# A change to a kernel

A Trainium2 kernel in raw Bass. Each change is traced through the code before it is run; then its result is given, and at the end why.

## The inputs

From the reference program:

~~~python
kernel_name = 'mk_seq_preln_d1_jaxref_r4_a7e169'
~~~

The reference program's inputs, by name, type and shape:

~~~text
L0_attn_x: float32 [4, 512, 512]
L0_attn_w_qkv: float32 [512, 1536]
L0_attn_w_out: float32 [512, 512]
L0_attn_ln_scale: float32 [32]
L0_attn_ln_bias: float32 [32]
L0_ffn_gate_weight: float32 [16, 512]
L0_ffn_expert_bias: float32 [16]
L0_ffn_gate_proj: float32 [16, 256, 512]
L0_ffn_up_proj: float32 [16, 256, 512]
L0_ffn_down_proj: float32 [16, 512, 256]
L0_ffn_shared_gate: float32 [256, 512]
L0_ffn_shared_up: float32 [256, 512]
L0_ffn_shared_down: float32 [512, 256]
~~~

## The kernel

This version passes the check below. Parts that the changes do not touch are left out, as marked.

~~~python
from contextlib import ExitStack
import numpy as np
import concourse.bass as bass
from concourse import mybir
F32 = mybir.dt.float32
F16 = mybir.dt.float16
I32 = mybir.dt.int32
ALU = mybir.AluOpType
ACT = mybir.ActivationFunctionType
AX_X = mybir.AxisListType.X
P = 128
B, N, E = 4, 512, 512
H, D = 16, 32
HG = P // D
NG = H // HG
T = B * N
MB = N // P
EC = E // P
NX, TOPK, NGR, GTOP = 16, 4, 4, 2
GSZ = NX // NGR
FF = 256
FC = FF // P
ROUTE_SCALE = 2.5
# ... lines 24 to 30 stand in the diff
NEG = 1.0e30
class Tile:
    def __init__(self, r, lo):
        self.r, self.lo, self.par = r, lo, lo % 2
    def at(self, d=0):
        return self.lo + d if self.r is None else self.r * 2 + (self.lo + d)
    def plus(self, d):
        return Tile(self.r, self.lo + d)
    def uses(self, d=0):
        return self.lo // 2 + 1 + d if self.r is None else self.r + (self.lo // 2 + 1 + d)
    def is_(self, n):
# ... lines 42 to 47 stand in the diff
        step(Tile(r, lo + 1))
def constants():
    c = {}
    inv = (1.0 / np.float32(10000.0) ** (np.arange(0, D, 2, dtype=np.float32) / np.float32(D))).astype(np.float32)
    t = np.arange(N, dtype=np.float32)[:, None] * inv[None, :]
    cos, sin = np.cos(t).astype(np.float32), np.sin(t).astype(np.float32)
    lay = lambda a: a.reshape(MB, P, D).transpose(1, 0, 2)
# ... lines 55 to 60 stand in the diff
    e = np.arange(NX)
    c["tie16"] = np.tile((e[None, :] < e[:, None]).reshape(1, NX * NX), (P, 1))
    g = np.arange(NGR)
    c["tie4"] = np.tile((g[None, :] < g[:, None]).reshape(1, NGR * NGR), (P, 1))
    c["iota"] = np.tile(np.arange(NCOL)[None, :], (P, 1))
    col = np.arange(NCOL).reshape(CH, P).T
    c["col_piece"] = col % JB
    c["col_onehot"] = (col // JB)[:, :, None] == e[None, None, :]
# ... lines 69 to 93 stand in the diff
        qT = over([NG, N])
        kT = over([NG, N])
# ... lines 96 to 101 stand in the diff
        gwT = sb("gwT", [P, EC, NX])
        ebias = sb("ebias", [P, NX])
        onehot = sb("onehot", [P, TB, TOPK, NX])
        cw = sb("cw", [P, TB, TOPK])
# ... lines 106 to 113 stand in the diff
        tile_hot = sb("tile_hot", [P, CH, RT])
        d16, d16i, d2 = sb("d16", [P, 2, NX]), sb("d16i", [P, 2, NX], I32), sb("d2", [P, 3, CH])
        sl = sb("sl", [P, TB, TOPK])
        att = ExitStack()
        sa = lambda n, s, d=F32: att.enter_context(nc.sbuf_tensor(n, s, d))
        xin = sa("xin", [P, MB, E])
        xres = sa("xres", [P, MB, E])
        vtok = sa("vtok", [P, MB, E])
# ... lines 122 to 124 left out
        s_p4 = sa("s_p4", [P, 2, HG, N])
        st = sa("st", [P, MB, 6])
        mv = sa("mv", [P, MB, 2])
# ... lines 128 to 133 stand in the diff
        sc, bi, mb, rank, ws = (sa(n, [P, MB, NX]) for n in ("sc", "bi", "mb", "rank", "ws"))
        sel = sa("sel", [P, MB, NX])
        gp = sa("gp", [P, 8, MB * NGR * 2])
# ... lines 137 to 142 left out
        ra = s_p4[:].rearrange("p a b n -> p (a b n)")[:, 0:MB * TOPK * P // 2].bitcast(F16).rearrange(
            "p (i r) -> p i r", i=MB * TOPK)
        rb = s_p4[:].rearrange("p a b n -> p (a b n)")[:, 1024:1024 + MB * TOPK * NCOL // 2].bitcast(F16).rearrange(
            "p (i c) -> p i c", i=MB * TOPK)
# ... lines 147 to 168 stand in the diff
        xT_ps, xT_sb, qkv_ps = sem("xT_ps"), sem("xT_sb"), sem("qkv_ps")
        rope_parts, rotated, mean_ready, centred, squares, hvar, hstd, hrstd, qkn_ready = map(sem, (
            "rope_parts", "rotated", "mean_ready", "centred", "squares", "hvar", "hstd", "hrstd", "qkn_ready"))
        v_sb, qkT_ps, qkT_sb = sem("v_sb"), sem("qkT_ps"), sem("qkT_sb")
        scores_ps, sq_done, p4_done, p4_masked, pv_done, att_done = map(sem, (
            "scores_ps", "sq_done", "p4_done", "p4_masked", "pv_done", "att_done"))
        proj_ps, x1_ready, var2, std2, xn2_ready = map(sem, ("proj_ps", "x1_ready", "var2", "std2", "xn2_ready"))
        x2T_ps, x2T_sb, logits_ps, scores_sig, sel_ready, pos_ps, ab_ready, tab_ps = map(sem, (
# ... lines 177 to 203 stand in the diff
            for k, v in cst.items():
                sp.dma_start(C[k][:], v).then_inc(consts_in, 16)
            for j in range(HG):
                if j < 2:
                    sp.dma_start(ln_s[64 * j:64 * j + 64, :], ln_scale[64 * j:64 * j + 64, :]).then_inc(consts_in, 16)
                else:
                    sp.dma_start(ln_b[64 * j - 128:64 * j - 64, :], ln_bias[64 * j - 128:64 * j - 64, :]).then_inc(consts_in, 16)
            sp.dma_start(gwT[:], gate_w).then_inc(consts_in, 16)
            sp.dma_start(ebias[:], expert_bias).then_inc(consts_in, 16)
# ... lines 213 to 279 stand in the diff
        def _(pe):
            pe.wait_ge(consts_in, 16 * NCST)
            pe.wait_ge(memset_done, 1)
            with pe.Fori(0, B) as b:
                for m in range(MB):
# ... lines 285 to 287 left out
                    for c in range(EC):
                        mm = pe.transpose(quad(bank[4 + m % 2])[:, c], xin[:, m, c * P:c * P + P], ident)
                    mm.then_inc(xT_ps, 1)
                pe.wait_ge(wqkv_in, 16)
                def qk_transposes(m):
# ... lines 293 to 295 left out
                    for w in range(2):
                        for g in range(NG):
                            mm = pe.transpose(quad(bank[6 + w])[:, g], qkn[:, w * E + g * P:w * E + g * P + P], ident)
                        mm.then_inc(qkT_ps, 1)
                for m in range(MB):
                    pe.wait_ge(xT_sb, b * MB + (m + 1))
                    for w in range(3):
                        if m:
                            pe.wait_ge(*((rope_parts, b * MB + m) if w < 2 else (v_sb, b * MB + m)))
                        for c in range(EC):
                            mm = pe.matmul(bank[w][:], xnT[:, c, m * P:m * P + P], wqkv[:, c, w * E:w * E + E],
                                           start=(c == 0), stop=(c == EC - 1))
                        mm.then_inc(qkv_ps, 1)
# ... lines 309 to 313 left out
                for i in range(NG * MB + 1):
                    if i < NG * MB:
                        g, kb = divmod(i, MB)
                        for j in range(HG):
                            if i:
                                pe.wait_ge(sq_done, b * (NG * MB * HG) + (HG * (i - 1) + j + 1))
# ... lines 320 to 322 left out
                    if i:
                        g, kb = divmod(i - 1, MB)
                        if kb == 0 and g:
                            pe.wait_ge(att_done, b * NG + g)
                        for j in range(HG):
                            pe.wait_ge(p4_masked, b * (NG * MB * HG) + (HG * (i - 1) + j + 1))
# ... lines 329 to 332 left out
                            mm = pe.matmul(bank[7][r, P * kb:N], ones[:, 0:D], p4,
                                           start=(kb == 0), stop=(kb == MB - 1), skip_group_check=True)
                        mm.then_inc(pv_done, 1)
                pe.wait_ge(wout_in, 16)
                pe.wait_ge(att_done, b * NG + NG)
                for m in range(MB):
                    for g in range(NG):
                        mm = pe.matmul(bank[m][:], attT[:, g, m * P:m * P + P], wout[:, g, :],
                                       start=(g == 0), stop=(g == NG - 1))
                    mm.then_inc(proj_ps, 1)
                def logits(m):
                    pe.wait_ge(x2T_sb, b * MB + (m + 1))
                    for c in range(EC):
                        mm = pe.matmul(bank[6][:, m * NX:m * NX + NX], x2T[:, m % 2, c, :], gwT[:, c, :],
                                       start=(c == 0), stop=(c == EC - 1))
                    return mm
                for m in range(MB):
                    pe.wait_ge(xn2_ready, b * MB + (m + 1))
                    if m >= 2:
                        pe.wait_ge(x2T_sb, b * MB + (m - 1))
                    for c in range(EC):
                        mm = pe.transpose(quad(bank[4 + m % 2])[:, c], xn2[:, m, c * P:c * P + P], ident)
                    mm.then_inc(x2T_ps, 1)
# ... lines 356 to 359 left out
                for m in range(MB):
                    o = bank[7][:, m * NX:m * NX + NX]
                    pe.matmul(o, C["before"][:], sel[:, m, :], start=True, stop=False)
                    mm = pe.matmul(o, ones[:], seen[:, m, :], start=False, stop=True)
                mm.then_inc(pos_ps, 1)
                pe.wait_ge(ab_ready, b + 1)
                for h in range(CH):
                    for i in range(MB * TOPK):
                        mm = pe.matmul(bank[6][:, h * P:h * P + P], rb[:, i, h * P:h * P + P], ra[:, i, :],
                                       start=(i == 0), stop=(i == MB * TOPK - 1))
                mm.then_inc(tab_ps, 1)
            pe.wait_ge(sel_ready, B + 1)
# ... lines 372 to 420 stand in the diff
            for h in range(CH):
# ... lines 422 to 440 stand in the diff
                for m in range(MB):
                    act.wait_ge(xT_ps, b * MB + (m + 1))
                    act.activation(xnT[:, :, m * P:m * P + P], quad(bank[4 + m % 2]), ACT.Copy).then_inc(xT_sb, 1)
                def qkT(m):
                    for w, dst in enumerate((qT, kT)):
                        act.wait_ge(qkT_ps, b * (2 * MB) + (2 * m + w + 1))
                        act.activation(dst[:, :, m * P:m * P + P], quad(bank[6 + w]), ACT.Identity,
                                       bias=ln_b[:, 0:1], scale=ln_s[:, 0:1]).then_inc(qkT_sb, 1)
                for m in range(MB):
                    act.wait_ge(qkv_ps, b * (3 * MB) + (3 * m + 3))
                    act.activation(vtok[:, m, :], bank[2][:], ACT.Copy).then_inc(v_sb, 1)
# ... lines 452 to 454 left out
                    act.activation(hs[:, 1, :], hs[:, 0, :], ACT.Sqrt, bias=eps[:, 0:1], scale=1.0 / D).then_inc(hstd, 1)
# ... lines 456 to 458 left out
                for i in range(NG * MB):
                    kb = i % MB
                    for j in range(HG):
                        n = HG * i + j
                        act.wait_ge(scores_ps, b * (NG * MB * HG) + (n + 1))
# ... lines 464 to 471 stand in the diff
                act.wait_ge(logits_ps, b + 1)
                act.activation(sc[:].rearrange("p m e -> p (m e)"), bank[6][:, 0:MB * NX], ACT.Sigmoid).then_inc(scores_sig, 1)
            def copy_T(t):
                k = t.par
# ... lines 476 to 504 stand in the diff
                for m in range(MB):
                    pool.wait_ge(rope_parts, b * MB + (m + 1))
                    pool.tensor_tensor(t1[:], t1[:], t2[:], ALU.add).then_inc(rotated, 1)
                    pool.wait_ge(mean_ready, b * MB + (m + 1))
                    pool.tensor_tensor(heads(t1[:]), heads(t1[:]), per_head(hs[:, 0, :]), ALU.subtract).then_inc(centred, 1)
# ... lines 510 to 512 left out
                    pool.tensor_tensor(heads(qkn[:]), heads(t1[:]), per_head(hs[:, 2, :]), ALU.mult).then_inc(qkn_ready, 1)
                for n in range(NG * MB * HG):
                    pool.wait_ge(p4_done, b * (NG * MB * HG) + (n + 1))
                    d = s_p4[:, (n // HG) % 2, n % HG, 0:P]
                    pool.tensor_tensor(d, d, C["causal"][:], ALU.mult).then_inc(p4_masked, 1)
            def step(t):
                k = t.par
                if not t.below(2):
# ... lines 521 to 551 stand in the diff
            dve.wait_ge(memset_done, 1)
            heads = lambda a: a.rearrange("p (h d) -> p h d", d=D)
# ... lines 554 to 560 left out
            def normed(dst, src, ready):
                dve.reciprocal(sd[:], sd[:])
                dve.drain()
# ... lines 564 to 569 stand in the diff
                    norm_stats(m, xin, var1 if m == MB - 1 else None)
                dve.wait_ge(std1, b + 1)
                normed(xin, xin, xn_ready)
                for m in range(MB):
# ... lines 574 to 577 left out
                    for w in range(2):
                        ps, a1, a2 = heads(bank[w][:]), heads(t1[:, w * E:w * E + E]), heads(t2[:, w * E:w * E + E])
                        dve.tensor_tensor(a1, ps, cos, ALU.mult)
                        for h in range(2):
                            lo, hi = h * D // 2, (1 - h) * D // 2
# ... lines 583 to 588 left out
                    dve.tensor_scalar(hs[:, 0, :], hs[:, 0, :], 1.0 / D, None, ALU.mult).then_inc(mean_ready, 1)
                    dve.wait_ge(squares, b * MB + (m + 1))
                    dve.tensor_reduce(hs[:, 0, :], heads(t2[:]), AX_X, ALU.add).then_inc(hvar, 1)
                    dve.wait_ge(hstd, b * MB + (m + 1))
                    dve.reciprocal(hs[:, 2, :], hs[:, 1, :]).then_inc(hrstd, 1)
                def finish(g):
                    dve.wait_ge(pv_done, b * (NG * MB) + (g * MB + MB))
                    dve.reciprocal(rec, bank[7][:])
                    dve.drain()
                    dve.tensor_tensor(attT[:, g, :], bank[6][:], rec, ALU.mult).then_inc(att_done, 1)
                for i in range(NG * MB):
                    kb = i % MB
                    if i >= 2:
                        dve.wait_ge(pv_done, b * (NG * MB) + (i - 1))
                    for j in range(HG):
# ... lines 604 to 609 stand in the diff
                dve.wait_ge(xres_in, b * 16 + 16)
                for m in range(MB):
                    dve.wait_ge(proj_ps, b * MB + (m + 1))
                    dve.tensor_tensor(xres[:, m, :], xres[:, m, :], bank[m][:], ALU.add).then_inc(x1_ready, 1)
                dve.drain()
                for m in range(MB):
# ... lines 616 to 621 stand in the diff
                dve.tensor_tensor(bi[:], sc[:], ebias[:].unsqueeze(1).to_broadcast([P, MB, NX]), ALU.add)
                dve.drain()
# ... lines 624 to 628 left out
                mx = gp[:, 0, 0:n2].rearrange("p (g two) -> p g two", two=2)
# ... lines 630 to 666 left out
                ranks(rank[:], mb[:], NX, C["tie16"][:])
                dve.tensor_scalar(sel[:], rank[:], float(TOPK), None, ALU.is_lt)
# ... lines 669 to 675 stand in the diff
                dve.drain()
                dve.tensor_scalar(tmp4[:, 0:MB], tmp4[:, 0:MB], 1e-20, None, ALU.add)
# ... lines 678 to 726 left out
            nt, base = d16[:, 0, :], d16[:, 1, :]
# ... lines 728 to 753 left out
            dve.tensor_scalar(d2[:, 0, :], d2[:, 0, :], -1.0, None, ALU.add)
            dve.drain()
# ... lines 756 to 812 stand in the diff
    a = {k.replace("L0_", ""): np.asarray(v) for k, v in inputs.items()}
    put = np.ascontiguousarray
# ... lines 815 to 821 stand in the diff
        "w_out": put(a["attn_w_out"].reshape(EC, P, E).transpose(1, 0, 2)),
        "ln_scale": put(np.tile(a["attn_ln_scale"], HG)[:, None]),
# ... lines 824 to 831 stand in the diff
    dram = lambda n, v: nc.dram_tensor(n, v.shape, F32, kind="ExternalInput").ap()
    aps = {k: dram(k, v) for k, v in arrays.items()}
    cst = {k: dram("const_" + k, v) for k, v in consts.items()}
    out = nc.dram_tensor("out", (B, N, E), F32, kind="ExternalOutput").ap()
    build(nc, cst=cst, out=out, **aps)
# ... lines 837 to 839 left out
~~~

## The check

Each version is built for the chip and then run in the instruction-level simulator with its race detector on. The run must end, and the outputs must be finite and agree with the reference within bounds. A version can fail by a data race, a semaphore race, a deadlock, NaN or inf, wrong values, a read of memory that it has not written, or a refusal by the build. The simulator fills memory that was never written with NaN and refuses most reads of bytes that still belong to an earlier tile.

## Change 1, to the kernel above

~~~diff
--- before.py
+++ after.py
@@ -24,7 +24,12 @@
 EPS = 1e-5
 TB = T // P
 RT = T * TOPK // P + NX
-NT = TB + RT
+NT = RT + TB
+XS, WS = 1024.0, 256.0
+HMAX = 4096.0
+NC6 = EC + FC
+HC = NC6 // 2
+PIECE = HC * E // 2
 JB = T // P
 NCOL = NX * JB
 CH = NCOL // P
@@ -42,6 +47,8 @@
         return self.r is None and self.lo == n
     def below(self, n):
         return self.r is None and self.lo < n
+    def shared(self):
+        return self.lo >= RT
 def tile_pairs(eng, lo, hi, step):
     with eng.Fori(0, (hi - lo) // 2) as r:
         step(Tile(r, lo))
@@ -55,6 +62,7 @@
     c["rope_cos"] = lay(np.concatenate([cos, cos], 1))
     c["rope_sin"] = lay(np.concatenate([-sin, sin], 1))
     c["ident"] = np.eye(P)
+    c["ident16"] = np.eye(P)
     i = np.arange(P)
     c["causal"] = i[:, None] <= i[None, :]
     c["before"] = i[:, None] < i[None, :]
@@ -69,25 +77,30 @@
     c["col_id"] = np.repeat((col // JB + 1)[:, :, None], P, 2)
     c["token"] = np.arange(T).reshape(TB, P).T
     return {k: np.ascontiguousarray(v.reshape(P, -1).astype(np.float32)) for k, v in c.items()}
-def build(nc, x, w_qkv, w_out, ln_scale, ln_bias, gate_w, expert_bias, w_gu, w_dn, cst, out):
+def build(nc, x, w_qkv, w_out, ln_scale, ln_bias, gate_w, expert_bias, w_experts, cst, out):
     ctx = ExitStack()
     with ctx:
         sb = lambda n, s, d=F32: ctx.enter_context(nc.sbuf_tensor(n, s, d))
         sem = lambda n: ctx.enter_context(nc.semaphore(n))
         x1_dram = nc.dram_tensor("x1_scratch", [TB, P, E], F32, kind="Internal").ap()
-        xn_dram = nc.dram_tensor("xn_scratch", [T, E], F32, kind="Internal").ap()
-        y_dram = nc.dram_tensor("y_scratch", [NT * P, E], F32, kind="Internal").ap()
+        xn_dram = nc.dram_tensor("xn_scratch", [T, 2 * E], F16, kind="Internal").ap()
+        w16_dram = nc.dram_tensor("w16_scratch", [(NX + 1) * P, 2, NC6, E], F16, kind="Internal").ap()
+        y_dram = nc.dram_tensor("y_scratch", [RT * P, E], F32, kind="Internal").ap()
         EW = EC * 2 * FF
         arena = sb("arena", [P, (NX + 1) * EW])
-        EARLY = 9
-        top = [EARLY * EW]
+        EARLY = 6
+        SPLIT = 3
+        stage = arena[:, EARLY * EW:EARLY * EW + 2 * HC * E].rearrange("p (j n) -> p j n", j=2)
+        halves = arena[:, EARLY * EW + 2 * HC * E:EARLY * EW + 4 * HC * E].bitcast(F16).rearrange(
+            "p (j h n) -> p j h n", j=2, h=2)
+        top = [(EARLY + SPLIT) * EW]
         def over(shape):
             n = int(np.prod(shape))
             a = arena[:, top[0]:top[0] + n]
             top[0] += n
             assert top[0] <= (NX + 1) * EW
             return a.rearrange("p (a b) -> p a b", a=shape[0]) if len(shape) == 2 else a
-        gu = arena[:].rearrange("p (e c n) -> p e c n", e=NX + 1, c=EC)
+        gu = arena[:].bitcast(F16).rearrange("p (e h c n) -> p e h c n", e=NX + 1, h=2, c=EC)
         wqkv = over([EC, 3 * E])
         wout = over([EC, E])
         xnT = over([EC, N])
@@ -96,6 +109,7 @@
         s_sq = over([HG, N])
         C = {k: sb("c_" + k, [P, v.shape[1]]) for k, v in cst.items()}
         ident = C["ident"][:]
+        ident16 = sb("ident16", [P, P], F16)
         ln_s, ln_b = sb("ln_s", [P, 1]), sb("ln_b", [P, 1])
         eps = sb("eps", [P, 1])
         ones = sb("ones", [P, P])
@@ -106,8 +120,8 @@
         pos = sb("pos", [P, TB, TOPK])
         slot_tab = sb("slot_tab", [P, CH, P])
         seen = sb("seen", [P, MB + 1, NX])
-        row_id = sb("row_id", [P, NT], I32)
-        expert_id = sb("expert_id", [P, NT], I32)
+        row_id = sb("row_id", [P, RT], I32)
+        expert_id = sb("expert_id", [P, RT], I32)
         slot_id = sb("slot_id", [P, TB, TOPK], I32)
         oh4 = sb("oh4", [P, MB * TOPK * NX])
         tmp4 = sb("tmp4", [P, MB])
@@ -128,6 +142,7 @@
         sd = sa("sd", [P, MB])
         hs = sa("hs", [P, 3, 2 * H])
         rec = t2[:, 0:N]
+        xn16 = vtok[:].rearrange("p m e -> p (m e)").bitcast(F16).rearrange("p (m h e) -> p m h e", m=MB, h=2)
         xn2 = xin
         attT = xnT
         x2T = t1[:].rearrange("p (k c n) -> p k c n", k=2, c=EC)
@@ -147,22 +162,28 @@
         att.close()
         moe = ExitStack()
         sm = lambda n, s, d=F32: moe.enter_context(nc.sbuf_tensor(n, s, d))
-        xg = sm("xg", [P, 2, E])
+        xg = sm("xg", [P, 2, 2 * EC, P], F16)
         gidx = sm("gidx", [P, 2], I32)
-        xgT = sm("xgT", [P, 2, EC, P])
-        wd = sm("wd", [P, 2, FC, E])
+        xgT = sm("xgT", [P, 2, 2 * EC, P], F16)
+        wd = sm("wd", [P, 2, 2, FC, E], F16)
         sg = sm("sg", [P, 2, FF])
         hh = sm("hh", [P, 2, FF])
-        hT = sm("hT", [P, 2, FC, P])
+        h16 = sm("h16", [P, 2, 2, FF], F16)
+        hsc = sm("hsc", [P, 2, 4])
+        hT = sm("hT", [P, 2, 2 * FC, P], F16)
         yy = sm("yy", [P, 2, E])
-        fin = sm("fin", [P, 2, 2, E])
+        x1r = sm("x1r", [P, 2, E])
         gath = sm("gath", [P, 2, TOPK, E])
         cidx = sm("cidx", [P, 2, TOPK], I32)
-        ccw = sm("ccw", [P, 2, TOPK])
         moe.close()
         bank = [ctx.enter_context(nc.psum_tensor(f"bank{i}", [P, 512], F32)) for i in range(8)]
         quad = lambda bk: bk[:].rearrange("p (c n) -> p c n", c=4)
-        consts_in, wqkv_in, wout_in, early_in, late_in = map(sem, ("consts_in", "wqkv_in", "wout_in", "early_in", "late_in"))
+        oct16 = lambda bk: bk[:].bitcast(F16).rearrange("p (c n) -> p c n", c=8)
+        consts_in, wqkv_in, wout_in, experts_in = map(sem, ("consts_in", "wqkv_in", "wout_in", "experts_in"))
+        stage_in = [sem("stage_in0"), sem("stage_in1")]
+        halves_out = [sem("halves_out0"), sem("halves_out1")]
+        hi_done, lo_done, xhi_done, xn16_ready, hsc_ready = map(sem, (
+            "hi_done", "lo_done", "xhi_done", "xn16_ready", "hsc_ready"))
         xin_in, xres_in, x1_out, xn2_out = map(sem, ("xin_in", "xres_in", "x1_out", "xn2_out"))
         memset_done = sem("memset_done")
         var1, std1, xn_ready = sem("var1"), sem("std1"), sem("xn_ready")
@@ -177,27 +198,30 @@
             "x2T_ps", "x2T_sb", "logits_ps", "scores_sig", "sel_ready", "pos_ps", "ab_ready", "tab_ps"))
         count_ps, tiles_known, ids_ps, ids_ready, slots_ready = map(sem, (
             "count_ps", "tiles_known", "ids_ps", "ids_ready", "slots_ready"))
-        shared_ids, chain = sem("shared_ids"), sem("chain")
+        chain = sem("chain")
         xg_in = [sem("xg_in0"), sem("xg_in1")]
+        rows_in = [sem("rows_in0"), sem("rows_in1")]
         wd_in = [sem("wd_in0"), sem("wd_in1")]
         y_out = [sem("y_out0"), sem("y_out1")]
         gT_ps, gT_sb, gu_ps, silu_done, h_ready, hT_ps, hT_sb, y_ps, y_sb = map(sem, (
             "gT_ps", "gT_sb", "gu_ps", "silu_done", "h_ready", "hT_ps", "hT_sb", "y_ps", "y_sb"))
-        fin_in = [sem("fin_in0"), sem("fin_in1")]
+        x1r_in = [sem("x1r_in0"), sem("x1r_in1")]
         gath_in = [sem("gath_in0"), sem("gath_in1")]
         fin_out = [sem("fin_out0"), sem("fin_out1")]
-        ccw_ready, fin_ready = sem("ccw_ready"), sem("fin_ready")
+        fin_ready = sem("fin_ready")
         NCST = len(cst) + 6
         block = ctx.enter_context(nc.Block())
-        def over_tiles(eng, step, first_routed=lambda: None):
+        def over_tiles(step):
             for t in range(3):
                 step(Tile(None, t))
-            tile_pairs(eng, 3, TB - 1, step)
-            step(Tile(None, TB - 1))
-            first_routed()
-            step(Tile(None, TB))
-            tile_pairs(eng, TB + 1, NT - 1, step)
+            yield 3, RT - 1
+            step(Tile(None, RT - 1))
+            step(Tile(None, RT))
+            yield RT + 1, NT - 1
             step(Tile(None, NT - 1))
+        def all_tiles(eng, step):
+            for lo, hi in over_tiles(step):
+                tile_pairs(eng, lo, hi, step)
         @block.sync
         def _(sp):
             sp.dma_start(xin[:], x[0]).then_inc(xin_in, 16)
@@ -213,67 +237,89 @@
             sp.dma_start(wqkv, w_qkv).then_inc(wqkv_in, 16)
             sp.dma_start(xres[:], x[0]).then_inc(xres_in, 16)
             sp.dma_start(wout, w_out).then_inc(wout_in, 16)
-            for e in range(EARLY):
-                sp.dma_start(gu[:, e], w_gu[e]).then_inc(early_in, 16)
+            def load_half(n):
+                if n >= 2:
+                    sp.wait_ge(lo_done, 2 * (n - 1))
+                e, j = divmod(n, 2)
+                sp.dma_start(stage[:, j], w_experts[e][:, j]).then_inc(stage_in[j], 16)
+            def store_half(n):
+                sp.wait_ge(lo_done, 2 * (n + 1))
+                e, j = divmod(n, 2)
+                sp.dma_start(w16_dram[e * P:e * P + P, :, HC * j:HC * j + HC, :].rearrange("p h c n -> p h (c n)"),
+                             halves[:, j]).then_inc(halves_out[j], 16)
+            def load_experts(lo, hi):
+                for j in range(2):
+                    sp.wait_ge(halves_out[j], 16 * hi)
+                for e in range(lo, hi):
+                    sp.dma_start(gu[:, e].rearrange("p h c n -> p h (c n)"),
+                                 w16_dram[e * P:e * P + P, :, 0:EC, :].rearrange("p h c n -> p h (c n)")
+                                 ).then_inc(experts_in, 16)
+            NH = 2 * (NX + 1)
+            load_half(0)
+            load_half(1)
+            for n in range(2):
+                store_half(n)
+                load_half(n + 2)
             for b in range(B):
+                for n in range(2 + 8 * b, 10 + 8 * b):
+                    store_half(n)
+                    if n + 2 < NH:
+                        load_half(n + 2)
+                if b == 1:
+                    load_experts(0, EARLY)
                 sp.wait_ge(x1_ready, MB * (b + 1))
                 sp.dma_start(x1_dram[MB * b:MB * b + MB].rearrange("m p e -> p m e"), xres[:]).then_inc(x1_out, 16)
-                sp.wait_ge(xn2_ready, MB * (b + 1))
-                sp.dma_start(xn_dram[N * b:N * b + N].rearrange("(m p) e -> p m e", p=P), xn2[:]).then_inc(xn2_out, 16)
+                sp.wait_ge(xn16_ready, b + 1)
+                sp.dma_start(xn_dram[N * b:N * b + N].rearrange("(m p) e -> p m e", p=P),
+                             xn16.rearrange("p m h e -> p m (h e)")).then_inc(xn2_out, 16)
                 if b + 1 < B:
-                    sp.wait_ge(xn2_out, 16 * (b + 1))
                     sp.wait_ge(x2T_ps, MB * (b + 1))
                     sp.dma_start(xin[:], x[b + 1]).then_inc(xin_in, 16)
                     sp.wait_ge(x1_out, 16 * (b + 1))
                     sp.dma_start(xres[:], x[b + 1]).then_inc(xres_in, 16)
             sp.wait_ge(proj_ps, MB * B)
             sp.wait_ge(tab_ps, B)
-            for e in range(EARLY, NX + 1):
-                sp.dma_start(gu[:, e], w_gu[e]).then_inc(late_in, 16)
+            load_experts(EARLY, NX + 1)
             sp.wait_ge(x1_out, 16 * B)
             sp.wait_ge(xn2_out, 16 * B)
-            sp.wait_ge(shared_ids, 1)
-            def store(t):
-                k = t.par
-                sp.wait_ge(y_sb, t.at(1))
-                sp.dma_start(y_dram[bass.ds(t.at() * P, P), :], yy[:, k]).then_inc(y_out[k], 16)
             def load(t):
                 k = t.par
+                if t.shared():
+                    sp.wait_ge(gT_ps, t.at(-1))
+                    sp.dma_start(xg[:, k].rearrange("p c n -> p (c n)"),
+                                 xn_dram[bass.ds(t.plus(-RT).at() * P, P), :]).then_inc(rows_in[k], 16)
                 if not t.below(2):
                     sp.wait_ge(y_ps, t.at(-1))
-                e = sp.value_load(expert_id[0:1, bass.ds(t.at(), 1)], min_val=0, max_val=NX)
-                sp.dma_start(wd[:, k].rearrange("p c n -> p (c n)"), w_dn[bass.ds(e * P, P), :]).then_inc(wd_in[k], 16)
+                e = 0
+                if not t.shared():
+                    e = sp.value_load(expert_id[0:1, bass.ds(t.at(), 1)], min_val=0, max_val=NX)
+                sp.dma_start(wd[:, k].rearrange("p h c n -> p h (c n)"),
+                             w16_dram[bass.ds(e * P, P), :, EC:NC6, :].rearrange("p h c n -> p h (c n)")
+                             ).then_inc(wd_in[k], 16)
+                if t.shared():
+                    if not (t.is_(RT) or t.is_(RT + 1)):
+                        sp.wait_ge(fin_ready, t.at(-RT - 1))
+                    sp.dma_start(x1r[:, k], x1_dram[bass.ds(t.plus(-RT).at(), 1)].rearrange("m p e -> p (m e)")
+                                 ).then_inc(x1r_in[k], 16)
+            def store(t):
+                k = t.par
+                if t.shared():
+                    sp.wait_ge(fin_ready, t.at(1 - RT))
+                    sp.dma_start(o[bass.ds(t.plus(-RT).at(), 1)].rearrange("m p e -> p (m e)"), yy[:, k]
+                                 ).then_inc(fin_out[k], 16)
+                else:
+                    sp.wait_ge(y_sb, t.at(1))
+                    sp.dma_start(y_dram[bass.ds(t.at() * P, P), :], yy[:, k]).then_inc(y_out[k], 16)
+            def step(t):
+                if not t.is_(NT - 1):
+                    load(t.plus(1))
+                if not t.is_(0):
+                    store(t.plus(-1))
+            o = out.rearrange("b (m p) e -> (b m) p e", p=P)
+            sp.wait_ge(ids_ready, 1)
             load(Tile(None, 0))
-            def step(t):
-                k = t.par
-                if t.is_(NT - 1):
-                    store(t)
-                    return
-                load(t.plus(1))
-                store(t)
-            step(Tile(None, 0))
-            tile_pairs(sp, 1, TB - 1, step)
-            sp.wait_ge(ids_ready, 1)
-            tile_pairs(sp, TB - 1, NT - 1, step)
-            step(Tile(None, NT - 1))
-            for k in range(2):
-                sp.wait_ge(y_out[k], 16 * NT // 2)
-            o = out.rearrange("b (m p) e -> (b m) p e", p=P)
-            def comb_in(m, k):
-                sp.dma_start(fin[:, k, 0], x1_dram[bass.ds(m, 1)].rearrange("m p e -> p (m e)")).then_inc(fin_in[k], 16)
-                sp.dma_start(fin[:, k, 1], y_dram[bass.ds(m * P, P), :]).then_inc(fin_in[k], 16)
-            def comb_out(m, k):
-                sp.wait_ge(fin_ready, m + 1)
-                sp.dma_start(o[bass.ds(m, 1)].rearrange("m p e -> p (m e)"), fin[:, k, 0]).then_inc(fin_out[k], 16)
-            comb_in(0, 0)
-            comb_in(1, 1)
-            with sp.Fori(0, TB // 2 - 1) as r:
-                for k in range(2):
-                    comb_out(2 * r + k, k)
-                    sp.wait_ge(fin_out[k], 16 * r + 16)
-                    comb_in(2 * r + k + 2, k)
-            for k in range(2):
-                comb_out(TB - 2 + k, k)
+            all_tiles(sp, step)
+            store(Tile(None, NT - 1))
             for k in range(2):
                 sp.wait_ge(fin_out[k], 16 * TB // 2)
         @block.tensor
@@ -372,49 +418,55 @@
             pe.matmul(bank[7][:, 0:NX], ones[:], seen[:, 0, :], start=True, stop=True).then_inc(count_ps, 1)
             def gather_T(t):
                 k = t.par
-                pe.wait_ge(xg_in[k], t.uses() * 16)
+                if t.shared():
+                    pe.wait_ge(rows_in[k], t.plus(-RT).uses() * 16)
+                else:
+                    pe.wait_ge(xg_in[k], t.uses() * 16)
                 if not t.below(2):
                     pe.wait_ge(gT_sb, t.at(-1))
-                for c in range(EC):
-                    mm = pe.transpose(quad(bank[k])[:, c], xg[:, k, c * P:c * P + P], ident)
+                for c in range(2 * EC):
+                    mm = pe.transpose(oct16(bank[k])[:, c], xg[:, k, c], ident16[:])
                 mm.then_inc(gT_ps, 1)
-            def gate_up(t, e):
-                k = t.par
-                pe.wait_ge(gT_sb, t.at(1))
-                if not t.below(2):
-                    pe.wait_ge(h_ready, t.at(-1))
-                for c in range(EC):
-                    w = gu[:, 0, c, :] if e is None else gu[:, bass.ds(e, 1), c, :]
-                    mm = pe.matmul(bank[2 + k][:], xgT[:, k, c, :], w, start=(c == 0), stop=(c == EC - 1))
-                mm.then_inc(gu_ps, 1)
-            def down(t):
+            def gate_up(t, e, chunks):
+                k = t.par
+                for c in chunks:
+                    for xh, wh in ((0, 0), (0, 1), (1, 0)):
+                        w = gu[:, 0, wh, c, :] if e is None else gu[:, bass.ds(e, 1), wh, c, :]
+                        mm = pe.matmul(bank[2 + k][:], xgT[:, k, xh * EC + c, :], w,
+                                       start=(c == 0 and xh + wh == 0), stop=(c == EC - 1 and xh == 1))
+                return mm
+            def hidden_T(t):
                 k = t.par
                 pe.wait_ge(h_ready, t.at(1))
                 if not t.below(1):
                     pe.wait_ge(hT_sb, t.at())
-                for c in range(FC):
-                    mm = pe.transpose(bank[4][:, c * P:c * P + P], hh[:, k, c * P:c * P + P], ident)
+                for c in range(2 * FC):
+                    mm = pe.transpose(oct16(bank[4])[:, c], h16[:, k, c // FC, (c % FC) * P:(c % FC) * P + P], ident16[:])
                 mm.then_inc(hT_ps, 1)
+            def down(t):
+                k = t.par
                 pe.wait_ge(hT_sb, t.at(1))
                 pe.wait_ge(wd_in[k], t.uses() * 16)
                 if not t.below(2):
                     pe.wait_ge(y_sb, t.at(-1))
                 for c in range(FC):
-                    mm = pe.matmul(bank[5 + k][:], hT[:, k, c, :], wd[:, k, c, :], start=(c == 0), stop=(c == FC - 1))
+                    for hh_, wh in ((0, 0), (0, 1), (1, 0)):
+                        mm = pe.matmul(bank[5 + k][:], hT[:, k, hh_ * FC + c, :], wd[:, k, wh, c, :],
+                                       start=(c == 0 and hh_ + wh == 0), stop=(c == FC - 1 and hh_ == 1))
                 mm.then_inc(y_ps, 1)
-            def step(t, routed):
-                k = t.par
-                e = pe.value_load(expert_id[0:1, bass.ds(t.at(), 1)], min_val=0, max_val=NX) if routed else None
+            def step(t):
+                e = None if t.shared() else pe.value_load(expert_id[0:1, bass.ds(t.at(), 1)], min_val=0, max_val=NX)
                 if not t.is_(NT - 1):
                     gather_T(t.plus(1))
-                gate_up(t, e)
+                pe.wait_ge(gT_sb, t.at(1))
+                if not t.below(2):
+                    pe.wait_ge(h_ready, t.at(-1))
+                gate_up(t, e, range(EC // 2))
+                if not t.is_(0):
+                    hidden_T(t.plus(-1))
+                gate_up(t, e, range(EC // 2, EC)).then_inc(gu_ps, 1)
                 if not t.is_(0):
                     down(t.plus(-1))
-            pe.wait_ge(early_in, 16 * EARLY)
-            gather_T(Tile(None, 0))
-            for t in range(3):
-                step(Tile(None, t), False)
-            tile_pairs(pe, 3, TB - 3, lambda t: step(t, False))
             pe.wait_ge(tiles_known, 1)
             for h in range(CH):
                 pe.matmul(bank[7][:, 0:RT], slot_tab[:, h, :], tile_hot[:, h, :], start=(h == 0), stop=(h == CH - 1))
@@ -422,19 +474,23 @@
                 mm = pe.matmul(bank[7][:, RT:2 * RT], C["col_id"][:, h * P:h * P + P], tile_hot[:, h, :],
                                start=(h == 0), stop=(h == CH - 1))
             mm.then_inc(ids_ps, 1)
-            step(Tile(None, TB - 3), False)
-            step(Tile(None, TB - 2), False)
-            step(Tile(None, TB - 1), False)
-            pe.wait_ge(late_in, 16 * (NX + 1 - EARLY))
             pe.wait_ge(ids_ready, 1)
-            tile_pairs(pe, TB, NT - 2, lambda t: step(t, True))
-            step(Tile(None, NT - 2), True)
-            step(Tile(None, NT - 1), True)
+            pe.wait_ge(experts_in, 16 * (NX + 1))
+            gather_T(Tile(None, 0))
+            all_tiles(pe, step)
+            hidden_T(Tile(None, NT - 1))
             down(Tile(None, NT - 1))
         @block.scalar
         def _(act):
             act.wait_ge(consts_in, 16 * NCST)
             act.wait_ge(memset_done, 1)
+            def split_hi(j, q):
+                a = slice(q * PIECE, q * PIECE + PIECE)
+                act.activation(halves[:, j, 0, a], stage[:, j, a], ACT.Copy, scale=WS).then_inc(hi_done, 1)
+            for j in range(2):
+                act.wait_ge(stage_in[j], 16)
+                for q in range(2):
+                    split_hi(j, q)
             with act.Fori(0, B) as b:
                 act.wait_ge(var1, b + 1)
                 act.activation(sd[:], mv[:, :, 1], ACT.Sqrt, bias=eps[:, 0:1]).then_inc(std1, 1)
@@ -464,8 +520,16 @@
                         if i:
                             act.wait_ge(p4_done, b * (NG * MB * HG) + (n - HG + 1))
                         act.activation(s_sq[:, j, 0:N - P * kb], bank[j][:, 0:N - P * kb], ACT.Square).then_inc(sq_done, 1)
+                    j, q = i // 2 % 2, i % 2
+                    if q == 0:
+                        act.wait_ge(stage_in[j], b * (16 * MB) + 16 * (i // 4 + 2))
+                        act.wait_ge(halves_out[j], b * (16 * MB) + 16 * (i // 4 + 1))
+                    split_hi(j, q)
                 act.wait_ge(var2, b + 1)
                 act.activation(sd[:], mv[:, :, 1], ACT.Sqrt, bias=eps[:, 0:1]).then_inc(std2, 1)
+                for m in range(MB):
+                    act.wait_ge(xn2_ready, b * MB + (m + 1))
+                    act.activation(xn16[:, m, 0, :], xn2[:, m, :], ACT.Copy, scale=XS).then_inc(xhi_done, 1)
                 for m in range(MB):
                     act.wait_ge(x2T_ps, b * MB + (m + 1))
                     act.activation(x2T[:, m % 2], quad(bank[4 + m % 2]), ACT.Copy).then_inc(x2T_sb, 1)
@@ -476,29 +540,27 @@
                 act.wait_ge(gT_ps, t.at(1))
                 if not t.below(2):
                     act.wait_ge(gu_ps, t.at(-1))
-                act.activation(xgT[:, k], quad(bank[k]), ACT.Copy).then_inc(gT_sb, 1)
+                act.activation(xgT[:, k], oct16(bank[k]), ACT.Copy).then_inc(gT_sb, 1)
             def step(t):
                 k = t.par
                 if not t.is_(NT - 1):
                     copy_T(t.plus(1))
                 act.wait_ge(gu_ps, t.at(1))
                 if not t.below(2):
-                    act.wait_ge(h_ready, t.at(-1))
-                act.activation(sg[:, k], bank[2 + k][:, 0:FF], ACT.Silu).then_inc(silu_done, 1)
+                    act.wait_ge(hsc_ready, t.at(-1))
+                act.activation(sg[:, k], bank[2 + k][:, 0:FF], ACT.Silu, scale=1.0 / (XS * WS)).then_inc(silu_done, 1)
             act.wait_ge(ab_ready, B)
             copy_T(Tile(None, 0))
-            over_tiles(act, step)
+            all_tiles(act, step)
         @block.gpsimd
         def _(pool):
             pool.memset(ones[:], 1.0)
             pool.memset(seen[:, 0, :], 0.0)
             pool.memset(slot_tab[:], 0.0)
             pool.memset(eps[:], EPS)
-            pool.memset(expert_id[:, 0:TB], 0)
             pool.drain()
             pool.memset(tile_hot[:], 0.0).then_inc(memset_done, 1)
             pool.wait_ge(consts_in, 16 * NCST)
-            pool.tensor_copy(row_id[:, 0:TB], C["token"][:]).then_inc(shared_ids, 1)
             heads = lambda a: a.rearrange("p (h d) -> p h d", d=D)
             per_head = lambda a: a.unsqueeze(2).to_broadcast([P, 2 * H, D])
             with pool.Fori(0, B) as b:
@@ -521,31 +583,33 @@
                     pool.wait_ge(gT_ps, t.at(-1))
                 pool.tensor_copy(gidx[:, k:k + 1], row_id[:, bass.ds(t.at(), 1)])
                 pool.drain()
-                pool.indirect_dma_start(out=xg[:, k], out_offset=None, in_=xn_dram,
+                pool.indirect_dma_start(out=xg[:, k].rearrange("p c n -> p (c n)"), out_offset=None, in_=xn_dram,
                                         in_offset=bass.IndirectOffsetOnAxis(ap=gidx[:, k:k + 1], axis=0)
                                         ).then_inc(xg_in[k], 16)
             pool.wait_ge(ab_ready, B)
             pool.wait_ge(xn2_out, 16 * B)
             pool.wait_ge(x1_out, 16 * B)
             pool.wait_ge(tab_ps, B)
-            over_tiles(pool, step, lambda: pool.wait_ge(ids_ready, 1))
-            pool.wait_ge(slots_ready, 1)
-            for k in range(2):
-                pool.wait_ge(y_out[k], 16 * NT // 2)
-            def comb(m, k):
-                pool.tensor_copy(cidx[:, k], slot_id[:, bass.ds(m, 1), :].rearrange("p a k -> p (a k)"))
-                pool.tensor_copy(ccw[:, k], cw[:, bass.ds(m, 1), :].rearrange("p a k -> p (a k)")).then_inc(ccw_ready, 1)
+            pool.wait_ge(ids_ready, 1)
+            for t in range(4):
+                step(Tile(None, t))
+            tile_pairs(pool, 4, RT, step)
+            def gather_slots(t):
+                k = t.par
+                if not (t.is_(0) or t.is_(1)):
+                    pool.wait_ge(fin_ready, t.at(-1))
+                pool.tensor_copy(cidx[:, k], slot_id[:, bass.ds(t.at(), 1), :].rearrange("p a k -> p (a k)"))
                 pool.drain()
                 for c in range(TOPK):
                     pool.indirect_dma_start(out=gath[:, k, c], out_offset=None, in_=y_dram,
                                             in_offset=bass.IndirectOffsetOnAxis(ap=cidx[:, k, c:c + 1], axis=0)
                                             ).then_inc(gath_in[k], 16)
-            comb(0, 0)
-            comb(1, 1)
-            with pool.Fori(1, TB // 2) as r:
-                for k in range(2):
-                    pool.wait_ge(fin_ready, r * 2 + (k - 1))
-                    comb(2 * r + k, k)
+            pool.wait_ge(slots_ready, 1)
+            for k in range(2):
+                pool.wait_ge(y_out[k], 16 * RT // 2)
+            for t in range(2):
+                gather_slots(Tile(None, t))
+            tile_pairs(pool, 2, TB, gather_slots)
         @block.vector
         def _(dve):
             dve.wait_ge(consts_in, 16 * NCST)
@@ -564,6 +628,14 @@
                 for m in range(MB):
                     dve.tensor_scalar(dst[:, m, :], src[:, m, :], mv[:, m, 0:1], sd[:, m:m + 1],
                                       ALU.subtract, ALU.mult).then_inc(ready, 1)
+            def split_lo(j, q):
+                a = slice(q * PIECE, q * PIECE + PIECE)
+                dve.scalar_tensor_tensor(out=halves[:, j, 1, a], in0=stage[:, j, a], scalar=WS, in1=halves[:, j, 0, a],
+                                         op0=ALU.mult, op1=ALU.subtract).then_inc(lo_done, 1)
+            dve.tensor_copy(ident16[:], C["ident16"][:]).then_inc(chain, 1)
+            for n in range(4):
+                dve.wait_ge(hi_done, n + 1)
+                split_lo(n // 2, n % 2)
             with dve.Fori(0, B) as b:
                 dve.wait_ge(xin_in, b * 16 + 16)
                 for m in range(MB):
@@ -604,6 +676,8 @@
                         dve.wait_ge(sq_done, b * (NG * MB * HG) + (HG * i + j + 1))
                         s2 = s_sq[:, j, 0:N - P * kb]
                         dve.tensor_tensor(s_p4[:, i % 2, j, 0:N - P * kb], s2, s2, ALU.mult).then_inc(p4_done, 1)
+                    dve.wait_ge(hi_done, b * (NG * MB) + (4 + i + 1))
+                    split_lo(i // 2 % 2, i % 2)
                     if i and kb == 0:
                         finish(i // MB - 1)
                 finish(NG - 1)
@@ -616,6 +690,11 @@
                     norm_stats(m, xres, var2 if m == MB - 1 else None)
                 dve.wait_ge(std2, b + 1)
                 normed(xn2, xres, xn2_ready)
+                for m in range(MB):
+                    dve.wait_ge(xhi_done, b * MB + (m + 1))
+                    i = dve.scalar_tensor_tensor(out=xn16[:, m, 1, :], in0=xn2[:, m, :], scalar=XS, in1=xn16[:, m, 0, :],
+                                                 op0=ALU.mult, op1=ALU.subtract)
+                i.then_inc(xn16_ready, 1)
                 fl = lambda a: a.rearrange("p m e -> p (m e)")
                 dve.tensor_copy(tok4[:], C["token"][:, bass.ds(b * MB, MB)])
                 dve.wait_ge(scores_sig, b + 1)
@@ -669,7 +748,7 @@
                 dve.drain()
                 for m in range(MB):
                     dve.tensor_tensor(seen[:, m + 1, :], seen[:, m, :], sel[:, m, :], ALU.add).then_inc(chain, 1)
-                    dve.wait_ge(chain, b * MB + (m + 1))
+                    dve.wait_ge(chain, b * MB + (m + 2))
                 dve.tensor_tensor(ws[:], sc[:], sel[:], ALU.mult).then_inc(sel_ready, 1)
                 dve.drain()
                 dve.tensor_reduce(tmp4[:, 0:MB], ws[:], AX_X, ALU.add)
@@ -756,57 +835,73 @@
             for h in range(CH):
                 k = dve.tensor_scalar(tile_hot[:, h, :], C["iota"][:, 0:RT], d2[:, 0, h:h + 1], None, ALU.is_equal)
             k.then_inc(tiles_known, 1)
-            def ids():
-                dve.wait_ge(ids_ps, 1)
-                dve.tensor_copy(row_id[:, TB:NT], bank[7][:, 0:RT])
-                dve.tensor_copy(expert_id[:, TB:NT], bank[7][:, RT:2 * RT]).then_inc(ids_ready, 1)
-                for m in range(TB):
-                    o = oh4[:, 0:TOPK * NX].rearrange("p (k e) -> p k e", k=TOPK)
-                    dve.tensor_tensor(o, onehot[:, m], base.unsqueeze(1).to_broadcast([P, TOPK, NX]), ALU.mult)
-                    dve.drain()
-                    dve.tensor_reduce(sl[:, m, :], o, AX_X, ALU.add)
-                    dve.drain()
-                dve.tensor_scalar(sl[:], sl[:], float(P), float(T), ALU.mult, ALU.add)
-                dve.drain()
-                dve.tensor_tensor(sl[:], sl[:], pos[:], ALU.add)
-                dve.drain()
-                dve.tensor_copy(slot_id[:], sl[:]).then_inc(slots_ready, 1)
-            def finish_h(t):
-                k = t.par
-                dve.wait_ge(hT_ps, t.at(1))
-                dve.tensor_copy(hT[:, k].rearrange("p c n -> p (c n)"), bank[4][:, 0:FF]).then_inc(hT_sb, 1)
-                dve.wait_ge(y_ps, t.at(1))
-                if not t.below(2):
-                    dve.wait_ge(y_out[k], t.uses(-1) * 16)
-                dve.tensor_copy(yy[:, k], bank[5 + k][:]).then_inc(y_sb, 1)
-            def step(t):
-                k = t.par
+            dve.wait_ge(ids_ps, 1)
+            dve.tensor_copy(row_id[:], bank[7][:, 0:RT])
+            dve.tensor_copy(expert_id[:], bank[7][:, RT:2 * RT]).then_inc(ids_ready, 1)
+            for m in range(0, TB, MB):
+                o = oh4[:].rearrange("p (m k e) -> p m k e", m=MB, k=TOPK)
+                dve.tensor_tensor(o, onehot[:, m:m + MB], base.unsqueeze(1).unsqueeze(1).to_broadcast(
+                    [P, MB, TOPK, NX]), ALU.mult)
+                dve.drain()
+                dve.tensor_reduce(sl[:, m:m + MB, :], o, AX_X, ALU.add)
+                dve.drain()
+            dve.scalar_tensor_tensor(out=sl[:], in0=sl[:], scalar=float(P), in1=pos[:], op0=ALU.mult, op1=ALU.add)
+            dve.drain()
+            dve.tensor_copy(slot_id[:], sl[:]).then_inc(slots_ready, 1)
+            def hidden(t):
+                k = t.par
+                h, mx = hh[:, k], hsc[:, k, 0:1]
                 dve.wait_ge(silu_done, t.at(1))
+                dve.tensor_tensor(h, sg[:, k], bank[2 + k][:, FF:2 * FF], ALU.mult).then_inc(hsc_ready, 1)
+                dve.drain()
+                dve.tensor_reduce(mx, h, AX_X, ALU.max, apply_absolute_value=True)
+                dve.drain()
+                dve.tensor_scalar(hsc[:, k, 1:2], mx, 1e-30, 1.0 / HMAX, ALU.max, ALU.mult)
+                dve.drain()
+                dve.reciprocal(hsc[:, k, 2:3], hsc[:, k, 1:2])
+                dve.tensor_scalar(hsc[:, k, 3:4], hsc[:, k, 1:2], 1.0 / (XS * WS * WS), None, ALU.mult)
+                dve.drain()
                 if not t.below(2):
                     dve.wait_ge(hT_ps, t.at(-1))
-                dve.tensor_tensor(hh[:, k], sg[:, k], bank[2 + k][:, FF:2 * FF], ALU.mult).then_inc(h_ready, 1)
-                if not t.is_(0):
-                    finish_h(t.plus(-1))
-            for t in range(3):
-                step(Tile(None, t))
-            tile_pairs(dve, 3, TB - 3, step)
-            ids()
-            tile_pairs(dve, TB - 3, NT - 1, step)
-            step(Tile(None, NT - 1))
-            finish_h(Tile(None, NT - 1))
-            with dve.Fori(0, TB // 2) as r:
-                for k in range(2):
-                    dve.wait_ge(fin_in[k], r * 32 + 32)
-                    dve.tensor_tensor(fin[:, k, 0], fin[:, k, 0], fin[:, k, 1], ALU.add)
+                dve.tensor_scalar(h, h, hsc[:, k, 2:3], None, ALU.mult)
+                dve.drain()
+                dve.tensor_copy(h16[:, k, 0], h)
+                dve.drain()
+                dve.tensor_tensor(h16[:, k, 1], h, h16[:, k, 0], ALU.subtract).then_inc(h_ready, 1)
+            def output(t):
+                k = t.par
+                dve.wait_ge(hT_ps, t.at(1))
+                dve.tensor_copy(hT[:, k], oct16(bank[4])[:, 0:2 * FC]).then_inc(hT_sb, 1)
+                if t.shared():
+                    s = t.plus(-RT)
+                    dve.wait_ge(x1r_in[k], s.uses() * 16)
+                    if s.is_(0) or s.is_(1):
+                        dve.wait_ge(y_out[k], 16 * RT // 2)
+                    else:
+                        dve.wait_ge(fin_out[k], s.uses(-1) * 16)
+                    dve.wait_ge(y_ps, t.at(1))
+                    dve.scalar_tensor_tensor(out=yy[:, k], in0=bank[5 + k][:], scalar=hsc[:, k, 3:4], in1=x1r[:, k],
+                                             op0=ALU.mult, op1=ALU.add).then_inc(y_sb, 1)
                     dve.drain()
-                    dve.wait_ge(gath_in[k], r * 16 * TOPK + 16 * TOPK)
-                    dve.wait_ge(ccw_ready, 2 * r + k + 1)
+                    dve.wait_ge(gath_in[k], s.uses() * (16 * TOPK))
                     for c in range(TOPK):
                         if c:
                             dve.drain()
-                        i = dve.scalar_tensor_tensor(out=fin[:, k, 0], in0=gath[:, k, c], scalar=ccw[:, k, c:c + 1],
-                                                     in1=fin[:, k, 0], op0=ALU.mult, op1=ALU.add)
+                        i = dve.scalar_tensor_tensor(out=yy[:, k], in0=gath[:, k, c], in1=yy[:, k],
+                                                     scalar=cw[:, bass.ds(s.at(), 1), c:c + 1].rearrange("p a k -> p (a k)"),
+                                                     op0=ALU.mult, op1=ALU.add)
                     i.then_inc(fin_ready, 1)
+                    return
+                if not t.below(2):
+                    dve.wait_ge(y_out[k], t.uses(-1) * 16)
+                dve.wait_ge(y_ps, t.at(1))
+                dve.tensor_scalar(yy[:, k], bank[5 + k][:], hsc[:, k, 3:4], None, ALU.mult).then_inc(y_sb, 1)
+            def step(t):
+                hidden(t)
+                if not t.is_(0):
+                    output(t.plus(-1))
+            all_tiles(dve, step)
+            output(Tile(None, NT - 1))
 def kernel(**inputs):
     import concourse.bacc as bacc
     from concourse.bass_utils import run_bass_kernel_spmd
@@ -815,7 +910,9 @@
     gate = np.concatenate([a["ffn_shared_gate"][None], a["ffn_gate_proj"]])
     up = np.concatenate([a["ffn_shared_up"][None], a["ffn_up_proj"]])
     down = np.concatenate([a["ffn_shared_down"][None], a["ffn_down_proj"]])
-    gu = np.concatenate([gate, up], 1)
+    gu = np.concatenate([gate, up], 1).transpose(0, 2, 1).reshape(NX + 1, EC, P, 2 * FF)
+    dn = down.transpose(0, 2, 1).reshape(NX + 1, FC, P, E)
+    chunks = np.concatenate([gu, dn], 1).transpose(0, 2, 1, 3)
     arrays = {
         "x": put(a["attn_x"].reshape(B, MB, P, E).transpose(0, 2, 1, 3)),
         "w_qkv": put(a["attn_w_qkv"].reshape(EC, P, 3 * E).transpose(1, 0, 2)),
@@ -824,8 +921,7 @@
         "ln_bias": put(np.tile(a["attn_ln_bias"], HG)[:, None]),
         "gate_w": put(a["ffn_gate_weight"].T.reshape(EC, P, NX).transpose(1, 0, 2)),
         "expert_bias": put(np.tile(a["ffn_expert_bias"][None, :], (P, 1))),
-        "w_gu": put(gu.transpose(0, 2, 1).reshape(NX + 1, EC, P, 2 * FF).transpose(0, 2, 1, 3)),
-        "w_dn": put(down.transpose(0, 2, 1).reshape(NX + 1, FC, P, E).transpose(0, 2, 1, 3).reshape((NX + 1) * P, FC * E)),
+        "w_experts": put(chunks.reshape(NX + 1, P, 2, HC * E)),
     }
     consts = constants()
     nc = bacc.Bacc("TRN2", target_bir_lowering=False, num_devices=1)
~~~

### Trace

1. Hunks in order.
 - Constants: `NT = RT + TB` with RT = 80, TB = 16, NT = 96; HC = 3, PIECE = 768. Routed tiles are 0..79 and shared tiles 80..95. `shared()` tests `lo >= RT`.
 - Arena: EARLY = 6; `stage` and `halves` sit in arena; `gu` becomes an F16 view; `w16_dram` is new.
 - `xn16` is an F16 view of `vtok`; `xn_dram` is F16, 2E wide.
 - The MoE buffers become F16 pairs; `hsc`, `h16` and `x1r` are new; `fin` and `ccw` go.
 - New semaphores are `experts_in`, `stage_in`, `halves_out`, `hi_done`, `lo_done`, `xhi_done`, `xn16_ready`, `hsc_ready`, `rows_in`, `x1r_in`.
 - SP: split and store of weights, the xn16 store, `load`/`store` by tile; the wait on `xn2_out` inside the batch loop goes.
 - PE: F16 transposes, three-product matmuls, `hidden_T` between the two gate_up halves.
 - ACT: `split_hi`, xn16 high half. Pool: `gather_slots`. DVE: `split_lo`, `hidden`, `output` with the combine folded in. Host: `w_experts`.

2. Sizes. EW = 2048 words. `stage` is 3072 words and `halves` 3072 words, together 6144 = 3·EW, so `top` is again 9·EW. One `gu` expert is 2·4·512 = 4096 F16 values = 2048 words. `vtok` has 2048 words = 4·2·512 F16. Eight F16 transposes of 128 columns fill 2048 bytes, one bank, in even aligned runs. `x1r` replaces a larger `fin`; `h16` adds 2 KiB.

3. Does the weight split count correctly? Before the batches ACT and DVE split halves 0 and 1 in four pieces. Each batch adds 16 pieces, eight halves, so 2 + 32 = 34 = NH. For b = 0, i = 0, half 2 on j = 0: ACT needs `stage_in[0]` ≥ 32 (loads 0 and 2) and `halves_out[0]` ≥ 16 (store 0). For b = 3, i = 15, half 33 on j = 1: `stage_in[1]` ≥ 192 + 80 = 272 = 17·16, and `halves_out[1]` ≥ 256. `load_half(n)` waits for 2(n−1) pieces, which is half n−2 complete. SP stores 2..9 in batch 0 and then waits for `x1_ready`; halves 10 and 11 are already loaded for the next batch. Neither a cycle nor a short count appears.

4. Expert loads. In batch 1, `load_experts(0, 6)` waits `halves_out[j]` ≥ 96, met by halves 0..11, and writes below 6·EW, clear of `stage`. The last call waits 272, so all readers of `halves` and `stage` are finished before their bytes are replaced. PE waits `experts_in` ≥ 272.

5. Is `xn16` safe as `vtok`? ACT writes it after `xn2_ready`, which follows attention's last read of vtok. SP's store waits `xn16_ready`. In batch b+1 ACT writes `vtok[:, m, :]` after `qkv_ps` only. The store's completion is `xn2_out`, and its wait before the next xin load is removed; SP now waits on it only after the batches. `xin_in` proves the later xin load complete, not the xn store. On a single queue the Trainium skill's DMA page says that a later descriptor's completion implies that an earlier one has finished reading, engine by engine, so silicon may be protected (both are 128-partition transfers); no semaphore orders the pair. This is an open read against write.

6. Tile walk. `over_tiles` does 0, 1, 2; pairs 3..78; 79, 80; pairs 81..94; 95. Parity is that of `lo`. In the first loop `plus(1)` reaches 79 at most, still routed. In the second, `Tile(r, 81).plus(-1)` is `Tile(r, 80)`, shared.

7. Handshakes at a middle tile, t = 40. PE: gather_T(41), half gate_up, hidden_T(39) on `h_ready` ≥ 40, then down(39) on `hT_sb` ≥ 40. DVE: hidden(40) waits `silu_done` ≥ 41 and `hT_ps` ≥ 39; output(39) waits `hT_ps` ≥ 40, then `y_ps` ≥ 40. DVE has done hidden(39) in its step 39, so PE's hidden_T(39) can proceed; no cycle. `sg` reuse is held by `hsc_ready`, the bank 2+k reuse by `h_ready`.

8. Scales: silu uses 1/(XS·WS), the up half retains XS·WS, and `hsc[3]` divides by XS·WS·WS after the row scale. `1e-30 / 4096` is still a normal fp32. `sl` drops the old +T, matching `y_dram` now starting at routed tile 0. `chain` begins one higher from the ident16 copy, and the printed wait is raised to m + 2.

9. Is `yy` free when the shared phase begins? output(80) should write yy[:, 0] only after tile 78's store has read it, which is y_out[0] = 640. The code tests `if s.is_(0) or s.is_(1): dve.wait_ge(y_out[k], 16 * RT // 2)`. `is_` requires `self.r is None`. DVE runs output(t−1), so output(80) comes from step(81), inside the loop over 81..94: s is `Tile(r, 0)` and `is_(0)` is false. The else branch waits `fin_out[0]` ≥ 16·uses(−1) = 16·(r + 0) = 0 on the first trip, which is no wait at all. The same happens to s = `Tile(r, 1)`. So neither `y_out` wait is ever emitted.

10. Can another line order tile 78's store before that write? The last `y_out[0]` wait on DVE is output(78)'s own, uses(−1) = 39, value 624, covering tile 76; output(79) waits on y_out[1]. `x1r_in[0]` for tile 80 comes from load(80), which SP's step(79) issues before store(78). `y_ps` ≥ 81 leads through PE to `rows_in`, whose later DMAs follow store(78) only in SP's issue order. Pool waits y_out ≥ 640 before its gathers, but DVE's `gath_in` wait stands after the write to `yy`. For tile 81 that gath_in wait, passed in output(80), does cover the missing one. For tile 80 no semaphore does.

11. Remaining deadlock check: load(82) waits `fin_ready` ≥ 1, from output(80), which needs gathers, which need y_out[1] = 640 from store(79), issued in SP's step 80 before load(82) in step 81. The chain runs to the end. fin_out for s = 2 is `uses(-1)` = 1, value 16, correct.

12. Weighing: tile 80's overwrite of yy[:, 0] against tile 78's outgoing DMA has no semaphore, and the vtok overwrite against the xn store has none either. The vtok one is met first. Both lean only on queue order of SP's DMAs, which a race detector is unlikely to accept; if it does accept it, the version would probably pass. The forecast is a data race between an outgoing DMA's SBUF read and a compute write.

Verdict before the run: it fails with a data race (chance of passing: 20 in 100).

### Result

The version passed the check.

## Why change 1 passed

A near version failed with a data race:

~~~text
RaceCondition: Single-core race (core 0)
READ(hsc) without proper synchronization with prior op WRITE(hsc) which is DVE instruction #1022, but this READ is only synchronized with DVE instructions through #1021.
Prior Instruction I-3772 : DVE Reciprocal out=[dt.float32@hsc_set+2:[[8, 128], [1, 1]]] in=[dt.float32@hsc_set+1:[[8, 128], [1, 1]]] 
[cut]
~~~

From that version to this one:

~~~diff
--- before.py
+++ after.py
@@ -201,4 +201,5 @@
         chain = sem("chain")
         xg_in = [sem("xg_in0"), sem("xg_in1")]
+        rows_in = [sem("rows_in0"), sem("rows_in1")]
         wd_in = [sem("wd_in0"), sem("wd_in1")]
         y_out = [sem("y_out0"), sem("y_out1")]
@@ -284,4 +285,8 @@
             def load(t):
                 k = t.par
+                if t.shared():
+                    sp.wait_ge(gT_ps, t.at(-1))
+                    sp.dma_start(xg[:, k].rearrange("p c n -> p (c n)"),
+                                 xn_dram[bass.ds(t.plus(-RT).at() * P, P), :]).then_inc(rows_in[k], 16)
                 if not t.below(2):
                     sp.wait_ge(y_ps, t.at(-1))
@@ -293,7 +298,4 @@
                              ).then_inc(wd_in[k], 16)
                 if t.shared():
-                    sp.wait_ge(gT_ps, t.at(-1))
-                    sp.dma_start(xg[:, k].rearrange("p c n -> p (c n)"),
-                                 xn_dram[bass.ds(t.plus(-RT).at() * P, P), :]).then_inc(xg_in[k], 16)
                     if not (t.is_(RT) or t.is_(RT + 1)):
                         sp.wait_ge(fin_ready, t.at(-RT - 1))
@@ -417,5 +419,8 @@
             def gather_T(t):
                 k = t.par
-                pe.wait_ge(xg_in[k], t.uses() * 16)
+                if t.shared():
+                    pe.wait_ge(rows_in[k], t.plus(-RT).uses() * 16)
+                else:
+                    pe.wait_ge(xg_in[k], t.uses() * 16)
                 if not t.below(2):
                     pe.wait_ge(gT_sb, t.at(-1))
@@ -856,4 +861,5 @@
                 dve.reciprocal(hsc[:, k, 2:3], hsc[:, k, 1:2])
                 dve.tensor_scalar(hsc[:, k, 3:4], hsc[:, k, 1:2], 1.0 / (XS * WS * WS), None, ALU.mult)
+                dve.drain()
                 if not t.below(2):
                     dve.wait_ge(hT_ps, t.at(-1))
~~~

The easiest place to break is the scalar chain in `hidden`. The reciprocal writes `hsc[:, k, 2:3]`, and `dve.tensor_scalar(h, h, hsc[:, k, 2:3], None, ALU.mult)` reads it. The near version had no `dve.drain()` after the `hsc[:, k, 3:4]` line. Its message names the Reciprocal at `hsc_set+2`, #1022, with the reader synchronized only through #1021. The printed part does not name the reader, but that `tensor_scalar` is the only line that reads column 2 of `hsc`. The wait on `hT_ps` concerns PE, and is skipped for tiles 0 and 1.

The rule comes from the message and, for the engine, the Trainium skill's Vector page: its pipeline flush makes no same-engine read-after-write safe. That page also measured that one intervening Vector op removes the stale read, and the `hsc[:, k, 3:4]` op intervenes, so harm on a chip is unclear.

The diff also moves the row load ahead of `sp.wait_ge(y_ps, t.at(-1))`. In the old order, `load(80)` needed `y_ps` ≥ 79 from `down(78)`, while PE's step 79 called `gather_T(80)` first, needing those rows: a deadlock by the code, not run as such. Now the row DMA waits only for `gT_ps` ≥ 79, met by `gather_T(78)`.

The trace in hindsight. The forecast was wrong. Step 12 turned queue order into a race on the guess that a detector is "unlikely to accept" it. Steps 5, 9 and 10 had the facts: as step 9 found, the missing `yy` wait is real, since `is_` needs `self.r is None`. But `y_ps` ≥ 81 follows `gather_T(82)`, which needs `rows_in[0]` ≥ 32, from a row load issued after `store(78)` on SP. The DMA page says that within one engine's queue a later completion implies that earlier reads finished, and both transfers have 128 partitions. The xn store stands likewise before the next xin load. Likely this order is what the checker accepted; the pass settles nothing about the chip.

So the passing version does have both places without their own semaphore wait; the evidence does not make them faults.

No step walked `hidden`'s drains: step 8 checked only its scales. Step 7 tried only t = 40, and step 11 never asked at `load(80)` whether the row load precedes the `y_ps` wait.

To carry over. When a change adds a chain of small same-engine Vector results, check for a drain or semaphore between each write and its read. Before calling an outgoing DMA's read unordered, check whether a later DMA of the same queue and engines is waited for, since that orders the earlier read.
